# A change to a kernel

A Trainium2 kernel in Tile for eight cores. Each change is traced through the code before it is run; then its result is given, and at the end why.

## The inputs

From the reference program:

~~~python
kernel_name = 'mk_macaron_d1_jaxref_r8_faab82'
_drawn_inputs = setup_float32
def setup_float32(seed: int=0):
    np.random.seed(seed)
    _w = jnp.asarray
    def _L0_attn_setup():
        import jax, jax.numpy as jnp
        import numpy as np
        B, S, D = (2, 256, 256)
        H, HD = (16, 128)
        NEG_INF = -1e+30
        def _rope_tables(seq_len, head_dim):
            freqs = 1.0 / 10000.0 ** (np.arange(0, head_dim, 2, dtype=np.float32) / head_dim)
            pos = np.arange(seq_len, dtype=np.float32)
            ang = np.outer(pos, freqs)
            return (jnp.asarray(np.cos(ang)), jnp.asarray(np.sin(ang)))
        def _apply_rope(x, cos, sin):
            x1 = x[..., 0::2]
            x2 = x[..., 1::2]
            rx1 = x1 * cos - x2 * sin
            rx2 = x1 * sin + x2 * cos
            return jnp.stack([rx1, rx2], axis=-1).reshape(x.shape)
        key = jax.random.key(0)
        ks = jax.random.split(key, 5)
        scale = 1.0 / np.sqrt(D)
        return {'x': jax.random.normal(ks[0], (B, S, D), dtype=jnp.float32), 'Wq': jax.random.normal(ks[1], (D, H * HD), dtype=jnp.float32) * scale, 'Wk': jax.random.normal(ks[2], (D, H * HD), dtype=jnp.float32) * scale, 'Wv': jax.random.normal(ks[3], (D, H * HD), dtype=jnp.float32) * scale, 'Wo': jax.random.normal(ks[4], (H * HD, D), dtype=jnp.float32) * scale}
    _L0_attn_in = _L0_attn_setup()
    def _L0_ffn_setup():
        import jax, jax.numpy as jnp
        import numpy as np
        NUM_EXPERTS = 4
        key = jax.random.key(0)
        k1, k2, k3 = jax.random.split(key, 3)
        B, N, H = (8, 256, 256)
        E = NUM_EXPERTS
        I = H * 4 // E
        x = jax.random.normal(k1, (B, N, H), dtype=jnp.float32)
        gate_up_proj = jax.random.normal(k2, (E, H, 2 * I), dtype=jnp.float32) * 0.02
        down_proj = jax.random.normal(k3, (E, I, H), dtype=jnp.float32) * 0.02
        return {'x': x, 'gate_up_proj': gate_up_proj, 'down_proj': down_proj}
    _L0_ffn_in = _L0_ffn_setup()
    _d = {'L0_attn_x': _L0_attn_in['x'], 'L0_attn_Wq': _L0_attn_in['Wq'], 'L0_attn_Wk': _L0_attn_in['Wk'], 'L0_attn_Wv': _L0_attn_in['Wv'], 'L0_attn_Wo': _L0_attn_in['Wo'], 'L0_ffn_gate_up_proj': _L0_ffn_in['gate_up_proj'], 'L0_ffn_down_proj': _L0_ffn_in['down_proj']}
    _x0 = _d['L0_attn_x']
    _d['L0_attn_x'] = jax.random.normal(jax.random.fold_in(jax.random.key(0), 1), (4, 1024, 256), dtype=_x0.dtype)
    del _x0
    return _d
def setup_float32(seed=0):
    import zlib
    import numpy as np
    out = dict(_drawn_inputs(seed))
    spreads = {}
    factors = {'L0_ffn_gate_up_proj': 3.498, 'L0_ffn_down_proj': 3.497}
    for name, (base, spread) in spreads.items():
        noise = np.random.default_rng([zlib.crc32(name.encode()), seed]).standard_normal(out[name].shape)
        drawn = base * np.exp(spread * noise) if base else spread * noise
        out[name] = jnp.asarray(drawn.astype(out[name].dtype))
    for name, factor in factors.items():
        out[name] = (out[name] * factor).astype(out[name].dtype)
    return out
def setup_inputs():
    return {k: jnp.asarray(v).astype(jnp.bfloat16) for k, v in setup_float32(0).items()}
~~~

## The kernel

This version passes the check below.

~~~python
import contextlib
import numpy as np
import ml_dtypes
import concourse.bass as bass
from concourse import mybir
from concourse.replica_groups import get_cc_xor_peer_info
BF = mybir.dt.bfloat16
F32 = mybir.dt.float32
I32 = mybir.dt.int32
AF = mybir.ActivationFunctionType
OP = mybir.AluOpType
ET = mybir.EngineType
P = 128
S = 1024
D = 256
NH = 8
SCALE = 1.0 / np.sqrt(128.0)
EPS = 1e-5
GRAM = 2.0 ** -7
LIMIT = 78.0
def input_shard_spec():
    return {}
def _tables():
    freqs = 1.0 / 10000.0 ** (np.arange(0, P, 2, dtype=np.float32) / P)
    ang = np.outer(np.arange(S, dtype=np.float32), freqs)
    cos, sin = np.cos(ang).T, np.sin(ang).T
    c = np.repeat(cos, 2, axis=0)
    s = np.repeat(sin, 2, axis=0)
    s[0::2] *= -1.0
    return np.concatenate([c, s], axis=1).astype(ml_dtypes.bfloat16)
def _recompute(tc, ins, out, tab_d, id_d):
    nc = tc.nc
    x, wq, wk, wv, wo = (ins["L0_attn_" + n] for n in ("x", "Wq", "Wk", "Wv", "Wo"))
    gup, dnp = ins["L0_ffn_gate_up_proj"], ins["L0_ffn_down_proj"]
    with (
        tc.tile_pool(name="fc", bufs=1) as fc,
        tc.tile_pool(name="fw", bufs=2) as fw,
        tc.tile_pool(name="fs", bufs=2, space=bass.MemoryType.PSUM) as fs,
        tc.tile_pool(name="fm", bufs=2, space=bass.MemoryType.PSUM) as fm,
        tc.tile_pool(name="ft", bufs=2, space=bass.MemoryType.PSUM) as ft,
    ):
        def wide(shape):
            return fs.tile(shape, F32, name="fs", tag="fs")
        def mid(shape):
            return fm.tile(shape, F32, name="fm", tag="fm")
        ident = fc.tile([P, P], BF, name="f_ident")
        nc.gpsimd.dma_start(out=ident[:], in_=id_d[:, :])
        tab = fc.tile([P, 2, S], BF, name="f_tab")
        nc.gpsimd.dma_start(out=tab[:], in_=tab_d[:, :].rearrange("p (c s) -> p c s", c=2))
        gu = fc.tile([P, 4, 2, 512], BF, name="f_gu")
        dn = fc.tile([P, 4, 2, D], BF, name="f_dn")
        for e in range(4):
            nc.gpsimd.dma_start(out=gu[:, e], in_=gup[e, :, :].rearrange("(k p) f -> p k f", p=P))
            nc.gpsimd.dma_start(out=dn[:, e], in_=dnp[e, :, :].rearrange("(k p) f -> p k f", p=P))
        nhalf = fc.tile([P, 1], F32, name="f_nhalf")
        nc.gpsimd.memset(nhalf[:], -0.5)
        xs = fc.tile([P, 8, D], BF, name="f_xs")
        x1 = fc.tile([P, 8, D], F32, name="f_x1")
        ys = fc.tile([P, 8, D], BF, name="f_ys")
        h2T = fc.tile([P, 2, S], BF, name="f_h2T")
        qT = fc.tile([P, S], BF, name="f_qT")
        kT = fc.tile([P, S], BF, name="f_kT")
        v_sb = fc.tile([P, 8, P], BF, name="f_v")
        ctxT = fc.tile([P, S], BF, name="f_ctxT")
        mask = fc.tile([P, 8, S], BF, name="f_mask")
        nc.gpsimd.memset(mask[:], 0.0)
        for i in range(8):
            nc.gpsimd.affine_select(out=mask[:, i, :], in_=mask[:, i, :], pattern=[[-1, S]], compare_op=OP.is_ge, fill=-1e30, base=i * P, channel_multiplier=1)
        def norm_flip(src):
            st = fw.tile([P, 6], F32, name="f_st")
            mv = fw.tile([P, 2], F32, name="f_mv")
            nc.vector.bn_stats(out=st[:], in_=src)
            nc.vector.bn_aggr(out=mv[:], in_=st[:])
            rs = fw.tile([P, 1], F32, name="f_rs")
            nc.vector.tensor_scalar(out=rs[:], in0=mv[:, 1:2], scalar1=EPS, scalar2=None, op0=OP.add)
            nc.gpsimd.tensor_tensor(out=rs[:], in0=rs[:], in1=nhalf[:], op=OP.pow)
            h = fw.tile([P, D], BF, name="f_h")
            nc.vector.tensor_scalar(out=h[:], in0=src, scalar1=mv[:, 0:1], scalar2=rs[:], op0=OP.subtract, op1=OP.mult)
            ps = ft.tile([P, 2, P], BF, name="ft", tag="ft")
            for k in range(2):
                nc.tensor.transpose(out=ps[:, k, :], in_=h[:, k * P:(k + 1) * P], identity=ident[:])
            return ps
        def at(t, i):
            return t[:, bass.ds(i, 1), :].rearrange("p a d -> p (a d)")
        def ffn(src, dst):
            with tc.For_i(0, 4) as e:
                hT = fw.tile([P, 2, 256], BF, name="f_hT")
                for f in range(2):
                    nc.scalar.copy(out=hT[:, :, f * P:(f + 1) * P], in_=norm_flip(at(src, 2 * e + f))[:])
                g_ps = wide([P, 4, 256])
                for c in range(4):
                    for k in range(2):
                        nc.tensor.matmul(g_ps[:, c, :], lhsT=at(gu[:, :, k, c * P:(c + 1) * P], e), rhs=hT[:, k, :], start=(k == 0), stop=(k == 1))
                th = fw.tile([P, 2, 256], F32, name="f_th")
                nc.scalar.activation(th[:], g_ps[:, 0:2], AF.Tanh, scale=0.5)
                nc.vector.scalar_tensor_tensor(out=th[:], in0=th[:], scalar=1.0, in1=g_ps[:, 0:2], op0=OP.add, op1=OP.mult)
                it = fw.tile([P, 2, 256], BF, name="f_it")
                nc.vector.tensor_tensor(out=it[:], in0=g_ps[:, 2:4], in1=th[:], op=OP.mult)
                for f in range(2):
                    d_ps = mid([P, D])
                    for c in range(2):
                        nc.tensor.matmul(d_ps[:], lhsT=it[:, c, f * P:(f + 1) * P], rhs=at(dn[:, :, c, :], e), start=(c == 0), stop=(c == 1))
                    nc.vector.scalar_tensor_tensor(out=at(dst, 2 * e + f), in0=d_ps[:], scalar=0.25, in1=at(src, 2 * e + f), op0=OP.mult, op1=OP.add)
        with tc.For_i(0, 4) as b:
            xv = x[bass.ds(b, 1), :, :].rearrange("b (f p e) d -> e p (b f) d", f=2, e=4)
            ov = out[bass.ds(b, 1), :, :].rearrange("b (f p e) d -> e p (b f) d", f=2, e=4)
            for e in range(4):
                nc.gpsimd.dma_start(out=xs[:, 2 * e:2 * e + 2, :], in_=xv[e])
            ffn(xs, x1)
            hv = h2T[:].rearrange("p k (f q e) -> p k e f q", f=2, e=4)
            with tc.For_i(0, 4) as e:
                for f in range(2):
                    nc.vector.tensor_copy(out=hv[:, :, bass.ds(e, 1), f, :].rearrange("p k e q -> p k (e q)"), in_=norm_flip(at(x1, 2 * e + f))[:])
            with tc.For_i(0, 2048, P) as c0:
                wh = fw.tile([P, 3, 2, P], BF, name="f_wh")
                for n, w in enumerate((wq, wk, wv)):
                    nc.gpsimd.dma_start(out=wh[:, n], in_=w[:, bass.ds(c0, P)].rearrange("(k p) f -> p k f", p=P))
                woh = fw.tile([P, D], BF, name="f_woh")
                nc.gpsimd.dma_start(out=woh[:], in_=wo[bass.ds(c0, P), :])
                for n, dst in enumerate((qT, kT)):
                    qb = fw.tile([P, S], BF, name="f_qb")
                    for t in range(2):
                        ps = mid([P, 512])
                        for k in range(2):
                            nc.tensor.matmul(ps[:], lhsT=wh[:, n, k, :], rhs=h2T[:, k, t * 512:(t + 1) * 512], start=(k == 0), stop=(k == 1))
                        nc.scalar.copy(out=qb[:, t * 512:(t + 1) * 512], in_=ps[:])
                    qs = fw.tile([P, S], BF, name="f_qs")
                    a = qb[:].rearrange("(i two) f -> i two f", two=2)
                    s = qs[:].rearrange("(i two) f -> i two f", two=2)
                    nc.gpsimd.dma_start(out=s[:, 0], in_=a[:, 1])
                    nc.gpsimd.dma_start(out=s[:, 1], in_=a[:, 0])
                    nc.vector.tensor_tensor(out=qb[:], in0=qb[:], in1=tab[:, 0, :], op=OP.mult)
                    nc.vector.tensor_tensor(out=qs[:], in0=qs[:], in1=tab[:, 1, :], op=OP.mult)
                    nc.vector.tensor_tensor(out=dst[:], in0=qb[:], in1=qs[:], op=OP.add)
                for j in range(8):
                    ps = mid([P, P])
                    for k in range(2):
                        nc.tensor.matmul(ps[:], lhsT=h2T[:, k, j * P:(j + 1) * P], rhs=wh[:, 2, k, :], start=(k == 0), stop=(k == 1))
                    nc.scalar.copy(out=v_sb[:, j, :], in_=ps[:])
                with tc.For_i(0, 8) as i:
                    ps = wide([P, S])
                    for a in range(0, S, 512):
                        nc.tensor.matmul(ps[:, a:a + 512], lhsT=qT[:, bass.ds(i * P, P)], rhs=kT[:, a:a + 512], start=True, stop=True)
                    sc = fw.tile([P, S], F32, name="f_sc")
                    nc.vector.scalar_tensor_tensor(out=sc[:], in0=ps[:], scalar=float(SCALE), in1=at(mask, i), op0=OP.mult, op1=OP.add)
                    m = fw.tile([P, 1], F32, name="f_m")
                    nc.vector.reduce_max(out=m[:], in_=sc[:], axis=mybir.AxisListType.X)
                    nc.vector.tensor_scalar(out=m[:], in0=m[:], scalar1=-1.0, scalar2=None, op0=OP.mult)
                    pe = fw.tile([P, S], BF, name="f_pe")
                    l = fw.tile([P, 1], F32, name="f_l")
                    nc.scalar.activation(pe[:], sc[:], AF.Exp, bias=m[:], accum_out=l[:])
                    nc.vector.reciprocal(out=l[:], in_=l[:])
                    pT = fw.tile([P, 8, P], BF, name="f_pT")
                    for j in range(8):
                        tp = ft.tile([P, P], BF, name="ft", tag="ft")
                        nc.tensor.transpose(out=tp[:], in_=pe[:, j * P:(j + 1) * P], identity=ident[:])
                        nc.vector.tensor_copy(out=pT[:, j, :], in_=tp[:])
                    cps = mid([P, P])
                    for j in range(8):
                        nc.tensor.matmul(cps[:], lhsT=pT[:, j, :], rhs=v_sb[:, j, :], start=(j == 0), stop=(j == 7))
                    cx = fw.tile([P, P], BF, name="f_cx")
                    nc.vector.tensor_scalar(out=cx[:], in0=cps[:], scalar1=l[:], scalar2=None, op0=OP.mult)
                    tp = ft.tile([P, P], BF, name="ft", tag="ft")
                    nc.tensor.transpose(out=tp[:], in_=cx[:], identity=ident[:])
                    nc.scalar.copy(out=ctxT[:, bass.ds(i * P, P)], in_=tp[:])
                cv = ctxT[:].rearrange("p (f q e) -> p e f q", f=2, e=4)
                for e in range(4):
                    for f in range(2):
                        ps = mid([P, D])
                        nc.tensor.matmul(ps[:], lhsT=cv[:, e, f, :], rhs=woh[:], start=True, stop=True)
                        nc.vector.tensor_tensor(out=x1[:, 2 * e + f, :], in0=x1[:, 2 * e + f, :], in1=ps[:], op=OP.add)
            ffn(x1, ys)
            for e in range(4):
                nc.gpsimd.dma_start(out=ov[e], in_=ys[:, 2 * e:2 * e + 2, :])
def kernel(tc, ins, outs):
    nc = tc.nc
    out = outs[0]
    tab_d = nc.inline_tensor(_tables(), name="rope_tab")
    id_d = nc.inline_tensor(np.eye(P).astype(ml_dtypes.bfloat16), name="ident_tab")
    with tc.tile_pool(name="outer", bufs=1) as op_:
        flag = op_.tile([1, 1], I32, name="flag")
        _fast(tc, ins, out, tab_d, id_d, flag)
        bad = nc.values_load(flag[0:1, 0:1], min_val=0, max_val=1 << 17, skip_runtime_bounds_check_because="only compared with zero")
        with tc.If(bad > 0, preferred_fallthrough_block=False):
            _recompute(tc, ins, out, tab_d, id_d)
def _fast(tc, ins, out, tab_d, id_d, flag):
    nc = tc.nc
    x, wq, wk, wv, wo = (ins["L0_attn_" + n] for n in ("x", "Wq", "Wk", "Wv", "Wo"))
    gup, dnp = ins["L0_ffn_gate_up_proj"], ins["L0_ffn_down_proj"]
    with (
        tc.tile_pool(name="const", bufs=1) as cp,
        tc.tile_pool(name="work", bufs=2) as wp,
        tc.tile_pool(name="ptp", bufs=3) as ptp,
        tc.tile_pool(name="sps", bufs=2, space=bass.MemoryType.PSUM) as sp_,
        tc.tile_pool(name="mps", bufs=2, space=bass.MemoryType.PSUM) as mp_,
        tc.tile_pool(name="small", bufs=2, space=bass.MemoryType.PSUM) as smallp,
    ):
        def s_ps(shape, dtype=F32):
            return sp_.tile(shape, dtype, name="s", tag="s")
        def m_ps(shape, dtype=F32):
            return mp_.tile(shape, dtype, name="m", tag="m")
        def small(shape, dtype=F32):
            return smallp.tile(shape, dtype, name="small", tag="small")
        pid = nc.sync.partition_id()
        bidx = pid // 2
        par = pid % 2
        x_sb = cp.tile([P, 4, D], BF, name="x_sb")
        xb = x[bass.ds(bidx, 1), :, :].rearrange("b (k q e r) d -> e r q (b k) d", k=4, e=2, r=2)
        def xload(k0, k1):
            for e in range(2):
                nc.sync.dma_start(out=x_sb[e * 64:(e + 1) * 64, k0:k1, :], in_=xb[e, bass.ds(par, 1), :, k0:k1, :].rearrange("r q k d -> (r q) k d"))
        apid = nc.scalar.partition_id()
        apar = nc.scalar.snap(apid % 2)
        nc.scalar.dma_start(
            out=x_sb[64:128, 0:1, :],
            in_=x[bass.ds(apid // 2, 1), :, :].rearrange("b (k q e r) d -> e r q (b k) d", k=4, e=2, r=2)[1, bass.ds(apar, 1), :, 0:1, :].rearrange("r q k d -> (r q) k d"),
        )
        nc.sync.dma_start(out=x_sb[0:64, 0:1, :], in_=xb[0, bass.ds(par, 1), :, 0:1, :].rearrange("r q k d -> (r q) k d"))
        xload(1, 4)
        ident = cp.tile([P, P], BF, name="ident")
        nc.scalar.dma_start(out=ident[:], in_=id_d[:, :])
        gu2 = cp.tile([P, 2, 2, 512], BF, name="gu2")
        for e in range(2):
            nc.sync.dma_start(out=gu2[:, e], in_=gup[bass.ds(par + 2 * e, 1), :, :].rearrange("e (k p) f -> p (e k) f", p=P))
        dn2 = cp.tile([P, 2, 2, D], BF, name="dn2")
        for e in range(2):
            nc.sync.dma_start(out=dn2[:, e], in_=dnp[bass.ds(par + 2 * e, 1), :, :].rearrange("e (k p) f -> p (e k) f", p=P))
        wg = cp.tile([P, 2, 2, 256], BF, name="wg")
        for i, w in enumerate((wq, wk)):
            nc.sync.dma_start(out=wg[:, i], in_=w[:, bass.ds(pid * 256, 256)].rearrange("(k p) f -> p k f", p=P))
        wq_sb = cp.tile([P, 2, 1024], BF, name="wq_sb")
        wk_sb = cp.tile([P, 2, 1024], BF, name="wk_sb")
        wv_sb = cp.tile([P, 2, 1024], BF, name="wv_sb")
        for w_sb, w in ((wv_sb, wv), (wq_sb, wq), (wk_sb, wk)):
            nc.sync.dma_start(out=w_sb[:], in_=w[:, bass.ds(par * 1024, 1024)].rearrange("(k p) f -> p k f", p=P))
        tab = cp.tile([P, 2, S], BF, name="tab")
        nc.sync.dma_start(out=tab[:], in_=tab_d[:, :].rearrange("p (c s) -> p c s", c=2))
        wo_sb = cp.tile([P, NH, D], BF, name="wo_sb")
        vpar = nc.vector.partition_id() % 2
        v_own = nc.vector.snap(vpar)
        v_peer = nc.vector.snap(1 - vpar)
        early = cp.tile([P, 2], F32, name="early")
        nc.vector.memset(early[:, bass.ds(v_own, 1)], 0.0)
        nc.vector.memset(early[:, bass.ds(v_peer, 1)], 0.0)
        nhalf = cp.tile([P, 4], F32, name="nhalf")
        nc.gpsimd.memset(nhalf[:], -0.5)
        zero = cp.tile([P, 512], BF, name="zero")
        nc.vector.memset(zero[:], 0.0)
        warm = cp.tile([P, 4], F32, name="warm")
        nc.scalar.activation(warm[:], nhalf[:], AF.Silu)
        x1 = cp.tile([P, 4, D], F32, name="x1")
        hx = cp.tile([P, 4, D], BF, name="hx")
        hr = cp.tile([P, 4, D], BF, name="hr")
        h2T = [cp.tile([P, 2, 256], BF, name="h2T%d" % b) for b in range(4)]
        qT = cp.tile([P, NH, S], BF, name="qT")
        kT = cp.tile([P, NH, S], BF, name="kT")
        v_sb = cp.tile([P, 8, NH, 130], BF, name="v_sb")
        nc.gpsimd.memset(v_sb[:, :, :, 128:129], 1.0)
        ctxT = cp.tile([P, NH, S], BF, name="ctxT")
        rl = cp.tile([P, NH, 8], F32, name="rl")
        rbuf = cp.tile([P, 4, D], BF, name="rbuf")
        wsb = cp.tile([P, 4, D], BF, name="wsb")
        ybuf = cp.tile([P, 4, D], BF, name="ybuf")
        gbuf = cp.tile([P, 4, 8, D], BF, name="gbuf")
        nc.vector.memset(flag[:], 0)
        ones = cp.tile([P, P], BF, name="ones")
        peak = cp.tile([P, 8, 4], F32, name="peak")
        fscale = cp.tile([P, 1], F32, name="fscale")
        safe = cp.tile([P, 1], F32, name="safe")
        root32 = cp.tile([P, 4], F32, name="root32")
        nc.gpsimd.memset(root32[:], 1.0 / 32)
        tabg = cp.tile([P, 2, S], BF, name="tabg")
        nc.gpsimd.memset(ones[:], 1.0)
        def stats(src, n):
            st = wp.tile([P, n, 6], F32, name="st", tag="st%d" % n, bufs=4)
            mv = wp.tile([P, n, 2], F32, name="mv", tag="mv%d" % n, bufs=4)
            for k in range(n):
                nc.vector.bn_stats(out=st[:, k, :], in_=src[:, k, :])
            for k in range(n):
                nc.vector.bn_aggr(out=mv[:, k, :], in_=st[:, k, :])
            return mv
        def rstd(mv, n):
            rs = wp.tile([P, n], F32, name="rs", tag="rs%d" % n, bufs=4)
            nc.vector.tensor_scalar(out=rs[:], in0=mv[:, :, 1], scalar1=EPS, scalar2=None, op0=OP.add)
            nc.gpsimd.tensor_tensor(out=rs[:], in0=rs[:], in1=nhalf[:, :n], op=OP.pow)
            return [(mv[:, k, 0:1], rs[:, k:k + 1]) for k in range(n)]
        def apply(dst, src, ms, eng=nc.vector):
            eng.tensor_scalar(out=dst, in0=src, scalar1=ms[0], scalar2=ms[1], op0=OP.subtract, op1=OP.mult)
        def popcount(v):
            return bin(v).count("1")
        def peer(arm, xor):
            return get_cc_xor_peer_info(arm.logical, xor, node_id_4=arm.node_id_4)
        def send(cc, sem, arm, xor, dst, src):
            pi = peer(arm, xor)
            cc.remote_dma(dst, src, remote_sem=cc.sems[sem], pid=pi.peer_pid, routing_id=pi.peer_routing_id, dma_engine_mask=pi.peer_dma_mask)
        def swap(cc, sem, dst, src):
            for arm in tc.SwitchCoreId([ET.Pool], n=128):
                send(cc, sem, arm, 1, dst, src)
                cc.wait_inc(cc.sems[sem], popcount(peer(arm, 1).peer_dma_mask), acquire=[dst])
        def flip_in(h):
            ps = small([P, 2, P], BF)
            for k in range(2):
                nc.tensor.transpose(out=ps[:, k, :], in_=h[:, k * P:(k + 1) * P], identity=ident[:])
            return ps
        def ffn_up(hT):
            gu_ps = m_ps([P, 4, 2, 64])
            for c in range(4):
                for e in range(2):
                    for k in range(2):
                        nc.tensor.matmul(gu_ps[:, c, e, :], lhsT=gu2[:, e, k, c * P:(c + 1) * P], rhs=hT[:, k, e * 64:(e + 1) * 64], start=(k == 0), stop=(k == 1))
            return gu_ps
        def ffn_down(d_ps, it):
            for e in range(2):
                for c in range(2):
                    nc.tensor.matmul(d_ps[e * 64:(e + 1) * 64, :], lhsT=it[:, c, e, :], rhs=dn2[:, e, c, :], start=(c == 0), stop=(c == 1))
        def front(b, cc):
            src, dst = x_sb[:, b, :], x1[:, b, :]
            v = {}
            def ln_stats(o):
                v["st"] = wp.tile([P, 6], F32, name="st", tag="st", bufs=8)
                v["mv"] = wp.tile([P, 2], F32, name="mv", tag="mv", bufs=8)
                nc.vector.bn_stats(out=v["st"][:], in_=o)
                nc.vector.bn_aggr(out=v["mv"][:], in_=v["st"][:])
            def ln_eps():
                v["rs"] = wp.tile([P, 1], F32, name="rs", tag="rs", bufs=8)
                nc.vector.tensor_scalar(out=v["rs"][:], in0=v["mv"][:, 1:2], scalar1=EPS, scalar2=None, op0=OP.add)
            def ln_pow():
                nc.gpsimd.tensor_tensor(out=v["rs"][:], in0=v["rs"][:], in1=nhalf[:, :1], op=OP.pow)
            def ln_apply(o, eng=nc.vector):
                v["h"] = wp.tile([P, D], BF, name="h", tag="h", bufs=6)
                apply(v["h"][:], o, (v["mv"][:, 0:1], v["rs"][:]), eng)
            def t_flip():
                v["ps"] = flip_in(v["h"])
            def t_c():
                v["hT"] = wp.tile([P, 2, P], BF, name="hT", tag="hT", bufs=4)
                nc.scalar.copy(out=v["hT"][:], in_=v["ps"][:])
            def t_d():
                v["gu"] = ffn_up(v["hT"])
            def t_e():
                v["th"] = wp.tile([P, 2, 2, 64], F32, name="th1", tag="th1", bufs=4)
                nc.scalar.activation(v["th"][:], v["gu"][:, 0:2], AF.Silu)
            def t_f():
                v["it"] = wp.tile([P, 2, 2, 64], BF, name="it1", tag="it1", bufs=4)
                nc.vector.tensor_tensor(out=v["it"][:], in0=v["gu"][:, 2:4], in1=v["th"][:], op=OP.mult)
            def t_g():
                v["d"] = s_ps([P, D])
                ffn_down(v["d"], v["it"])
            def t_h():
                nc.vector.scalar_tensor_tensor(out=dst, in0=v["d"][:], scalar=0.5, in1=src, op0=OP.mult, op1=OP.add)
            def t_i():
                ln_stats(dst)
                ln_eps()
            def t_o():
                nc.scalar.copy(out=hx[:, b], in_=v["ps"][:].rearrange("p k q -> p (k q)"))
            def t_p():
                swap(cc, b, hr[:, b], hx[:, b])
            to = h2T[b][:].rearrange("p k (q e r) -> p r k e q", r=2, e=2)
            def t_q():
                nc.scalar.copy(out=to[:, bass.ds(apar, 1)].rearrange("p r k e q -> p (r k) e q"), in_=hx[:, b].rearrange("p (k e q) -> p k e q", k=2, e=2))
            def t_r():
                nc.vector.tensor_copy(out=to[:, bass.ds(v_peer, 1)].rearrange("p r k e q -> p (r k) e q"), in_=hr[:, b].rearrange("p (k e q) -> p k e q", k=2, e=2))
            return dict(
                S=lambda: (ln_stats(src), ln_eps()), R=ln_eps, P=ln_pow, a=lambda: ln_apply(src, nc.vector), b=t_flip, c=t_c, d=t_d, e=t_e, f=t_f, g=t_g,
                h=t_h, i=t_i, l=ln_pow, m=lambda: ln_apply(dst), n=t_flip, o=t_o, p=t_p, q=t_q, r=t_r,
            )
        def score_bound(cc):
            v = {}
            def gram(i):
                if i == 0:
                    v["g"] = small([P, 4, P])
                for h in range(2):
                    for k in range(2):
                        w = wg[:, i, k, h * P:(h + 1) * P]
                        nc.tensor.matmul(v["g"][:, 2 * i + h, :], lhsT=w, rhs=w, start=(k == 0), stop=(k == 1))
            def evac(n):
                v["a"] = wp.tile([P, 4, P], BF, name="gram", tag="gram", bufs=2)
                if n == 0:
                    nc.scalar.mul(out=v["a"][:], in_=v["g"][:], mul=GRAM)
                else:
                    nc.scalar.copy(out=v["a"][:], in_=v["g"][:])
            def square():
                v["g"] = small([P, 4, P])
                for n in range(4):
                    nc.tensor.matmul(v["g"][:, n, :], lhsT=v["a"][:, n, :], rhs=v["a"][:, n, :], start=True, stop=True)
            def square_elems():
                v["sq"] = wp.tile([P, 4, P], BF, name="gramsq", bufs=1)
                nc.scalar.activation(v["sq"][:], v["g"][:], AF.Square)
            def col_sums():
                v["c"] = small([P, 4])
                for n in range(4):
                    nc.tensor.matmul(v["c"][:, n:n + 1], lhsT=v["sq"][:, n, :], rhs=ones[:, 0:1], start=True, stop=True)
            def z0():
                v["cb"] = wp.tile([P, 4], BF, name="colsum", bufs=1)
                nc.vector.tensor_copy(out=v["cb"][:], in_=v["c"][:])
            def z1():
                v["t"] = small([P, 4])
                nc.tensor.matmul(v["t"][:], lhsT=ones[:], rhs=v["cb"][:], start=True, stop=True)
            def z2():
                v["r"] = wp.tile([P, 4], F32, name="root", bufs=1)
                nc.vector.tensor_scalar(out=v["r"][:], in0=v["t"][:], scalar1=2.0 ** -120, scalar2=None, op0=OP.max)
            def z3():
                nc.gpsimd.tensor_tensor(out=v["r"][:], in0=v["r"][:], in1=root32[:], op=OP.pow)
            def b0():
                cc.remote_dma_broadcast_einops(peak[:], v["r"][:], remote_sem=cc.sems[12], repeat="R p f -> S p R f")
            def c0():
                cc.wait_inc(cc.sems[12], 16, acquire=[peak[:]])
            def z4():
                mx = wp.tile([P, 2], F32, name="peakmax", bufs=1)
                nc.vector.tensor_reduce(out=mx[:], in_=peak[:].rearrange("p r (i h) -> p i r h", i=2), op=OP.max, axis=mybir.AxisListType.XY)
                nc.vector.tensor_tensor(out=safe[:], in0=mx[:, 0:1], in1=mx[:, 1:2], op=OP.mult)
                nc.vector.reciprocal(out=safe[:], in_=safe[:])
                nc.vector.tensor_scalar(out=safe[:], in0=safe[:], scalar1=float(LIMIT * GRAM / (1.04 * D * SCALE)), scalar2=1.0, op0=OP.mult, op1=OP.min)
                nc.vector.tensor_scalar(out=flag[:], in0=safe[0:1, :], scalar1=1.0, scalar2=None, op0=OP.is_lt)
                nc.vector.tensor_scalar(out=fscale[:], in0=safe[:], scalar1=float(SCALE), scalar2=None, op0=OP.mult)
            def t0():
                nc.vector.tensor_scalar(out=tabg[:], in0=tab[:], scalar1=safe[:], scalar2=None, op0=OP.mult)
            return dict(
                G0=lambda: gram(0), G1=lambda: gram(1), E0=lambda: evac(0), E1=lambda: evac(1), E2=lambda: evac(2), H0=square, H1=square, H2=square,
                U0=square_elems, Y0=col_sums, Z0=z0, Z1=z1, Z2=z2, Z3=z3, Z4=z4, B0=b0, C0=c0, T0=t0,
            )
        def proj_mm(h, t, i, qb, ev=True):
            w_sb = (wq_sb, wk_sb)[i]
            ps = m_ps([P, 512])
            for c in range(2):
                for k in range(2):
                    nc.tensor.matmul(ps[:, c * 256:(c + 1) * 256], lhsT=w_sb[:, k, h * P:(h + 1) * P], rhs=h2T[2 * t + c][:, k, :], start=(k == 0), stop=(k == 1))
            if ev:
                nc.scalar.copy(out=qb[:, i], in_=ps[:])
            return ps
        def qb_tile():
            return wp.tile([P, 2, 512], BF, name="qb", tag="qb", bufs=4)
        def rope_a(qb, t):
            qs = rope_swap(qb)
            return qs, rope_cos(qb, t)
        def rope_swap(qb):
            qs = wp.tile([P, 2, 512], BF, name="qs", tag="qs", bufs=4)
            a = qb[:].rearrange("(i two) c f -> i two c f", two=2)
            s = qs[:].rearrange("(i two) c f -> i two c f", two=2)
            nc.sync.dma_start(out=s[:, 0], in_=a[:, 1])
            nc.sync.dma_start(out=s[:, 1], in_=a[:, 0])
            return qs
        def rope_cos(qb, t, tab=tabg):
            cos = tab[:, 0:1, t * 512:(t + 1) * 512].broadcast_to([P, 2, 512])
            qc = wp.tile([P, 2, 512], BF, name="qc", tag="qc", bufs=3)
            nc.gpsimd.tensor_tensor(out=qc[:], in0=qb[:], in1=cos, op=OP.mult)
            return qc
        def rope_b(h, t, qs, qc, tab=tabg):
            sin = tab[:, 1:2, t * 512:(t + 1) * 512].broadcast_to([P, 2, 512])
            nc.vector.tensor_tensor(out=qs[:], in0=qs[:], in1=sin, op=OP.mult)
            for i, dst in enumerate((qT, kT)):
                nc.vector.tensor_tensor(out=dst[:, h, t * 512:(t + 1) * 512], in0=qc[:, i], in1=qs[:, i], op=OP.add)
        def proj_v(i, c, ev=True):
            ps = m_ps([P, 512])
            for k in range(2):
                nc.tensor.matmul(ps[:], lhsT=h2T[i // 2][:, k, (i % 2) * P:(i % 2 + 1) * P], rhs=wv_sb[:, k, c * 512:(c + 1) * 512], start=(k == 0), stop=(k == 1))
            if ev:
                v_evac(i, c, ps)
            return ps
        def v_evac(i, c, ps):
            eng = nc.scalar.copy if c else nc.vector.tensor_copy
            eng(out=v_sb[:, i, c * 4:c * 4 + 4, 0:128], in_=ps[:].rearrange("p (h d) -> p h d", d=P))
        mark = {}
        order = "A0 A1 A2 B0 A3 C0 A4 B1 A5 C1 A6 A7 B2 B3 C2 B4 B5 B6 B7 C3 C4 C5 C6 C7".split()
        items = [(int(o[1]), "AB".index(o[0])) for o in order if o[0] in "AB"]
        def raw(u):
            return (u.h, u.q0 // 512) in items[:4]
        class Unit:
            def __init__(self, h, q0, nt):
                self.h, self.q0, self.nt, self.t0 = h, q0, nt, q0 // P
                kt = list(range(self.t0 + nt))
                w = {j: min(nt, self.t0 + nt - j) * P for j in kt}
                groups, cur, tot = [], [], 0
                for j in kt:
                    if tot + w[j] > 1024:
                        groups.append(cur)
                        cur, tot = [], 0
                    cur.append(j)
                    tot += w[j]
                groups.append(cur)
                self.w, self.groups = w, groups[::-1]
                self.total = sum(w.values())
                self.off, self.col, self.pv, self.cx = 0, {}, None, None
            def start(self):
                self.pt = ptp.tile([P, 1920 + 128], BF, name="pt", tag="pt")
            def scores(self, g):
                h, pt, qe = self.h, self.pt, self.q0 + self.nt * P
                ps = s_ps([P, 1024])
                o, off = 0, self.off
                for j in self.groups[g]:
                    w = self.w[j]
                    mark["pe"] = nc.tensor.matmul(ps[:, o:o + w], lhsT=kT[:, h, j * P:(j + 1) * P], rhs=qT[:, h, qe - w:qe], start=True, stop=True).ins
                    self.col[j] = off + o + w - self.nt * P
                    o += w
                nc.scalar.activation(pt[:, off:off + o], ps[:, 0:o], AF.Exp, bias=-6.0, scale=fscale[:] if raw(self) else float(SCALE))
                dg = [j for j in self.groups[g] if j >= self.t0]
                for a in range(0, len(dg), 2):
                    j = dg[a]
                    step = self.w[j]
                    c0 = self.col[j] + (j - self.t0) * P
                    v = pt[:, c0:c0 + 2 * step].rearrange("p (a b) -> p a b", b=step)[:, :, 0:P]
                    nc.gpsimd.affine_select(out=v, in_=v, pattern=[[0, 2], [1, P]], compare_op=OP.is_ge, fill=0.0, base=0, channel_multiplier=-1)
                self.off += o
            def context(self, i):
                h = self.h
                i2, ii = divmod(i, 2)
                if i == 0:
                    self.cx = wp.tile([P, 4, P], BF, name="cx", tag="cx", bufs=3)
                if ii == 0:
                    self.pv = small([P, 2, 130])
                pv = self.pv
                js = list(range(self.t0 + i + 1))
                for n, j in enumerate(js):
                    c0 = self.col[j] + i * P
                    nc.tensor.matmul(pv[:, ii, 0:129], lhsT=self.pt[:, c0:c0 + P], rhs=v_sb[:, j, h, 0:129], start=(n == 0), stop=(n == len(js) - 1))
                if ii:
                    a = self.t0 + i2 * 2
                    r = rl[:, h, a:a + 2]
                    nc.vector.reciprocal(out=r, in_=pv[:, :, 128])
                    mark["dve"] = nc.vector.tensor_tensor(out=self.cx[:, i2 * 2:i2 * 2 + 2, :], in0=pv[:, :, 0:128], in1=r.unsqueeze(2).broadcast_to([P, 2, P]), op=OP.mult).ins
            def flip(self):
                tp = small([P, 4, P], BF)
                for i in range(self.nt):
                    nc.tensor.transpose(out=tp[:, i, :], in_=self.cx[:, i, :], identity=ident[:])
                nb = self.nt // 2
                nc.vector.tensor_copy(
                    out=ctxT[:, self.h, self.q0:self.q0 + self.nt * P].rearrange("p (b r e q) -> p b e r q", b=nb, r=2, e=2),
                    in_=tp[:, 0:self.nt].rearrange("p a f -> p (a f)").rearrange("p (b q e r) -> p b e r q", b=nb, r=2, e=2),
                )
        part = {}
        def wo_mm(b, h0, h1):
            po = m_ps([P, 2, D])
            for r in range(2):
                for h in range(h0, h1):
                    nc.tensor.matmul(po[:, r, :], lhsT=ctxT[:, h, b * 256 + r * P:b * 256 + (r + 1) * P], rhs=wo_sb[:, h, :], start=(h == h0), stop=(h == h1 - 1))
            own = po[:, bass.ds(v_own, 1), :].rearrange("p r d -> p (r d)")
            oth = po[:, bass.ds(v_peer, 1), :].rearrange("p r d -> p (r d)")
            if h1 < NH:
                po_o = wp.tile([P, D], F32, name="part_o", tag="part_o", bufs=1)
                po_p = wp.tile([P, D], F32, name="part_p", tag="part_p", bufs=1)
                nc.vector.tensor_copy(out=po_p[:], in_=oth)
                nc.vector.tensor_tensor(out=po_o[:], in0=own, in1=x1[:, b], op=OP.add)
                part[b] = (po_o, po_p)
                return
            ow = wp.tile([P, D], F32, name="ow", tag="ow", bufs=2)
            if b in part:
                po_o, po_p = part[b]
                nc.vector.tensor_tensor(out=wsb[:, b], in0=oth, in1=po_p[:], op=OP.add)
                nc.vector.tensor_tensor(out=ow[:], in0=own, in1=po_o[:], op=OP.add)
            else:
                nc.vector.tensor_copy(out=wsb[:, b], in_=oth)
                nc.vector.tensor_tensor(out=ow[:], in0=own, in1=x1[:, b], op=OP.add)
            part[b] = ow
        def post(b, cc):
            ow = part[b]
            swap(cc, 4 + b, rbuf[:, b], wsb[:, b])
            yield
            yield
            x2 = wp.tile([P, D], F32, name="x2", tag="x2", bufs=2)
            nc.vector.tensor_tensor(out=x2[:], in0=ow[:], in1=rbuf[:, b], op=OP.add)
            h3 = wp.tile([P, D], BF, name="h3", tag="h3", bufs=2)
            (ms,) = rstd(stats(x2[:].unsqueeze(1), 1), 1)
            yield
            if b < 2:
                yield
            apply(h3[:], x2[:], ms)
            yield
            ps = flip_in(h3)
            hT = wp.tile([P, 2, P], BF, name="hT3", tag="hT3", bufs=2)
            nc.scalar.copy(out=hT[:], in_=ps[:])
            yield
            gu_ps = ffn_up(hT)
            th = wp.tile([P, 2, 2, 64], F32, name="th", tag="th", bufs=2)
            nc.scalar.activation(th[:], gu_ps[:, 0:2], AF.Tanh, scale=0.5)
            nc.vector.scalar_tensor_tensor(out=th[:], in0=th[:], scalar=1.0, in1=gu_ps[:, 0:2], op0=OP.add, op1=OP.mult)
            it = wp.tile([P, 2, 2, 64], BF, name="it", tag="it", bufs=2)
            nc.vector.tensor_tensor(out=it[:], in0=gu_ps[:, 2:4], in1=th[:], op=OP.mult)
            yield
            d_ps = m_ps([P, D])
            ffn_down(d_ps, it)
            nc.vector.scalar_tensor_tensor(out=ybuf[:, b], in0=d_ps[:], scalar=0.25, in1=x2[:], op0=OP.mult, op1=OP.add)
            yield
            for arm in tc.SwitchCoreId([ET.Pool, ET.SP] + [ET.Activation] * (b == 3), n=128):
                me = arm.logical % 8
                send(cc, 8 + b, arm, me, gbuf[:, b, me, :], ybuf[:, b])
                if me == 0:
                    n = sum(popcount(get_cc_xor_peer_info(arm.logical ^ m, m, node_id_4=arm.node_id_4).peer_dma_mask) for m in range(8))
                    cc.wait_inc(cc.sems[8 + b], n, acquire=[gbuf[:, b]])
                    for e in range(2):
                        (nc.scalar if e and b == 3 else nc.sync).dma_start(
                            out=out[:, b * 256:(b + 1) * 256, :].rearrange("b (q e r) d -> e q b (r d)", e=2, r=2)[e],
                            in_=gbuf[e * 64:(e + 1) * 64, b].rearrange("q (b r) d -> q b (r d)", r=2),
                        )
            yield
        with tc.collective(replica_groups=[list(range(8))], shared_outs=[hr[:], rbuf[:], gbuf[:], peak[:]], sems=13) as cc:
            spec = dict(A=(0, 4), B=(512, 2), C=(768, 2))
            units = [Unit(int(o[1]), *spec[o[0]]) for o in order]
            use = [n for n, o in enumerate(order) if o[0] in "AB"]
            last = {k: max(n for n, o in enumerate(order) if o[0] == k) for k in "ABC"}
            pend = []
            state = dict(nproj=0)
            def project():
                n = state["nproj"]
                state["nproj"] += 1
                if n >= len(items):
                    return
                h, t = items[n]
                qb = qb_tile()
                yield
                for i in range(2):
                    proj_mm(h, t, i, qb)
                    yield
                pend.append((h, t, *rope_a(qb, t)))
            def rope_fin():
                if pend:
                    rope_b(*pend.pop(0))
            def run(g):
                for _ in g:
                    pass
            def v_tile(i):
                for c in range(2):
                    proj_v(i, c)
            seq = (
                "S0 P0 S1 a0 P1 S2 z z z z z b0 c0 a1 P2 S3 z z z z z d0 a2 b1 P3 e0 z b2 c1 f0 c2 z z z d1 a3 d2 e1 g0 f1 e2 b3 G0 h0 c3 G1 f2 g1 i0 E0 d3 h1 l0 H0 i1 "
                "e3 g2 E1 m0 l1 f3 z z n0 h2 H1 o0 m1 z g3 E2 i2 p0 n1 q0 h3 z H2 o1 l2 i3 q1 U0 p1 m2 r0 z z z z z z Y0 l3 n2 V01 Z0 o2 m3 q2 Z1 V00 p2 r1 W01 Z2 n3 "
                "W00 Z3 z J01 o3 q3 B0 z J00 K01 r2 p3 z J11 K00 z J10 D0 M0 K11 z J20 K10 r3 D1 z J21 K20 C0 M1 z J31 K21 Z4 T0 J30 D2 K31 N0 V41 K30 M2 D3 V40 W41 N1 "
                "V51 W40 M3 W51 N2 V50 V61 W50 W61 N3 V60 V71 W60 W71 V70 V21 W70 W21 V20 V31 W20 W31 V30 V11 W30 W11 V10 W10 "
            ).split()
            fr = [front(b, cc) for b in range(4)]
            bound = score_bound(cc)
            hold = {}
            def task(n):
                k, i = n[0], int(n[1]) if len(n) > 1 else 0
                if k == "z":
                    spin(1, 256)
                elif k == "V":
                    hold[n[1:]] = proj_v(i, int(n[2]), False)
                elif k == "W":
                    v_evac(i, int(n[2]), hold[n[1:]])
                elif k == "J":
                    hold["J" + n[1:]] = proj_mm(*items[i], int(n[2]), None, False)
                elif k == "K":
                    if "qb%d" % i not in hold:
                        hold["qb%d" % i] = qb_tile()
                    nc.scalar.copy(out=hold["qb%d" % i][:, int(n[2])], in_=hold["J" + n[1:]][:])
                elif k == "D":
                    hold["qs%d" % i] = rope_swap(hold["qb%d" % i])
                elif k == "M":
                    hold["qc%d" % i] = rope_cos(hold["qb%d" % i], items[i][1], tab if i < 4 else tabg)
                elif k == "N":
                    rope_b(*items[i], hold["qs%d" % i], hold["qc%d" % i], tab if i < 4 else tabg)
                elif k in "GEHUYZBCT":
                    bound[n]()
                else:
                    fr[i][k]()
            with tc.manual_schedule(engines={ET.PE, ET.Activation, ET.DVE, ET.Pool}):
                idle = s_ps([P, 1024])
                def spin(n, w):
                    for _ in range(n):
                        nc.tensor.matmul(idle[:, 0:w], lhsT=zero[:, 0:P], rhs=zero[:, 0:w], start=True, stop=True)
                spin(14, 512)
                for n in seq:
                    task(n)
            state["nproj"] = 4
            LEAD = 5
            vq = []
            posts = []
            def tick():
                with contextlib.ExitStack() as es:
                    for i in mark.values():
                        es.enter_context(tc.issue_after(i))
                    for p in list(posts):
                        try:
                            next(p)
                        except StopIteration:
                            posts.remove(p)
            prev = pprev = None
            for n, u in enumerate(units):
                if n == 4:
                    nc.sync.dma_start(out=wo_sb[:], in_=wo[bass.ds(par * 1024, 1024), :].rearrange("(h p) f -> p h f", p=P))
                pj = project() if state["nproj"] < len(use) and use[state["nproj"]] <= n + LEAD else iter(())
                next(pj, None)
                u.start()
                nctx = prev.nt if prev else 0
                per = max(1, nctx // 2)
                for g in range(2):
                    u.scores(g)
                    if g == 0 and pprev:
                        pprev.flip()
                    for i in range(g * per, min(nctx, (g + 1) * per)):
                        prev.context(i)
                        if i == g * per and g == 0:
                            rope_fin()
                    if g == 0 and not prev:
                        rope_fin()
                    next(pj, None)
                    if n >= 1 and vq:
                        proj_v(*vq.pop(0))
                    tick()
                next(pj, None)
                pprev, prev = prev, u
                if n == last['A'] + 2:
                    for b in range(2):
                        wo_mm(b, 0, NH)
                        posts.append(post(b, cc))
                if n == last['B'] + 2:
                    wo_mm(2, 0, NH)
                    posts.append(post(2, cc))
                if n == 23:
                    wo_mm(3, 0, 6)
            pprev.flip()
            for g in range(2):
                prev.context(g)
            prev.flip()
            while posts:
                tick()
            wo_mm(3, 6, NH)
            last = post(3, cc)
            next(last)
            idle2 = s_ps([P, 512])
            for _ in range(12):
                nc.tensor.matmul(idle2[:], lhsT=zero[:, 0:P], rhs=zero[:], start=True, stop=True)
            for _ in last:
                pass
~~~

## The check

Each version is built for the chip and then run in the instruction-level simulator with its race detector on. The run must end, and the outputs must be finite and agree with the reference within bounds. A version can fail by a data race, a semaphore race, a deadlock, NaN or inf, wrong values, a read of memory that it has not written, or a refusal by the build. The simulator fills memory that was never written with NaN and refuses most reads of bytes that still belong to an earlier tile. Tile gives a tile its slot at its first write; tiles of one tag take their slots in the order in which the code first writes them, while other ready work may be reordered; a deadlock over slots is found when the kernel is built. The race detector takes semaphore waits and drains, with what follows from them, as order. Queue order serves between TensorE's matmuls and transposes, except in the row-tile case below; on another engine it does not order a compute instruction's write after an earlier compute instruction's read, whatever the distance. It also counts as data races, when nothing orders them, two engines on one PSUM bank and 32-partition quadrant, reads included; two matmuls from different row tiles of one tiling mode into one bank and quadrant; and two Pool instructions in which different Q7 cores both read or both write the same 16 partitions, the cores being counted from each operand's start partition. A wait on an engine's compute instruction covers its earlier compute instructions. Most reads of SBUF or PSUM bytes last written under another tensor's name are refused, padding included.

## Change 1, to the kernel above

~~~diff
--- before.py
+++ after.py
@@ -463,7 +463,7 @@
         order = "A0 A1 A2 B0 A3 C0 A4 B1 A5 C1 A6 A7 B2 B3 C2 B4 B5 B6 B7 C3 C4 C5 C6 C7".split()
         items = [(int(o[1]), "AB".index(o[0])) for o in order if o[0] in "AB"]
         def raw(u):
-            return (u.h, u.q0 // 512) in items[:4]
+            return (u.h, u.q0 // 512) in items[:1]
         class Unit:
             def __init__(self, h, q0, nt):
                 self.h, self.q0, self.nt, self.t0 = h, q0, nt, q0 // P
@@ -645,9 +645,9 @@
                 elif k == "D":
                     hold["qs%d" % i] = rope_swap(hold["qb%d" % i])
                 elif k == "M":
-                    hold["qc%d" % i] = rope_cos(hold["qb%d" % i], items[i][1], tab if i < 4 else tabg)
+                    hold["qc%d" % i] = rope_cos(hold["qb%d" % i], items[i][1], tab if i < 1 else tabg)
                 elif k == "N":
-                    rope_b(*items[i], hold["qs%d" % i], hold["qc%d" % i], tab if i < 4 else tabg)
+                    rope_b(*items[i], hold["qs%d" % i], hold["qc%d" % i], tab if i < 1 else tabg)
                 elif k in "GEHUYZBCT":
                     bound[n]()
                 else:
~~~

### Trace

1. The diff, hunk by hunk.
 - `raw(u)`: `items[:4]` becomes `items[:1]`. This alters which units take `scale=fscale[:]` in the Exp activation and which take `float(SCALE)`.
 - `M` task: `tab if i < 4` becomes `tab if i < 1`. This alters the cosine operand of `rope_cos`, a Pool `tensor_tensor`, for i = 1, 2, 3, from tile `tab` to tile `tabg`.
 - `N` task: the same for the sine operand of `rope_b`, on the Vector engine.
 No PSUM bank, semaphore, pool tag or shape changes.

2. Values of `items`. The A and B entries of `order` begin A0 A1 A2 B0 A3, so items are (0,0), (1,0), (2,0), (0,1), (3,0). Before the change, A0, A1, A2, B0 and C0 (q0 = 768, 768 // 512 = 1, h = 0) were raw. Now only A0 is.

3. Do mixed scalings spoil the scores? `tabg` is `tab` times `safe`, applied to q and k alike, with `safe` capped at 1.0. B0 would use q and its own k chunk from `tabg`, and keys of t = 0 from `tab`, with scale `SCALE`. With `safe` = 1, `tabg` equals `tab` and `fscale` equals `SCALE`, so nothing differs. With `safe` < 1, `op0=OP.is_lt` sets `flag`, and `_recompute` rewrites the output. For the unscaled keys, q still carries one factor of `safe`, which is what `fscale` gave. Scaling closes as arithmetic, provided `tabg` holds its values when read.

4. Who writes `tabg`, and when? The allocation is `tabg = cp.tile([P, 2, S], BF, name="tabg")`; no memset or DMA of it appears in `_fast`. The only writer is `t0`: `nc.vector.tensor_scalar(out=tabg[:], in0=tab[:], scalar1=safe[:], ...)`, issued by token `T0`.

5. Token order in `seq`, around the moved reads: `J10 D0 M0 K11 z J20 K10 r3 D1 z J21 K20 C0 M1 z J31 K21 Z4 T0 J30 D2 K31 N0 V41 K30 M2 N... D3 ... N1 ... M3 ... N2 ... N3`. The loop `for n in seq: task(n)` emits in this order.
 - M0: i = 0, `0 < 1`, reads `tab`. Safe.
 - M1: i = 1, `1 < 1` is false, reads `tabg[:, 0:1, 0:512]` (items[1] = (1,0), t = 0).
 - T0 comes five tokens after M1: z, J31, K21, Z4, T0.
 - N0 uses `tab`; N1 comes after T0 and reads `tabg` legitimately.
 - M2 and M3 come after T0, so their reads follow the write.

6. Could anything make M1 run after T0? Dependencies are taken from the access history as the code emits it, so at M1 there is no earlier write of `tabg` to wait for. The dependency that does form runs the other way: T0's write must follow M1's read. The block is under `tc.manual_schedule(engines={ET.PE, ET.Activation, ET.DVE, ET.Pool})`, which fixes the order within Pool and within DVE; a reordering that would place T0 first is not on offer, because the write-after-read edge forbids it. C0, just before M1, is `cc.wait_inc(cc.sems[12], 16, acquire=[peak[:]])`; it delivers `peak`, not `tabg`. Z4, which makes `safe` from `peak`, is itself later than M1.

7. What does M1 then read? 512 cosine columns in each of 128 partitions, of a tile whose first write has not occurred. The tile has no written content under its name, and a slot is given only at the first write. The bytes are therefore unwritten (NaN fill) or not yet the tile's. If the read were let through, `qc1` = `qb1` times NaN would enter `rope_b(*items[1], ...)`, hence `qT` and `kT` of head 1, columns 0 to 511, then the A1 scores. That consequence comes later than the read.

8. Remaining places, briefly. The later items, i >= 4, go through `tabg` both before and after the change; the M and N tokens stop at 3 and the rest goes through `rope_a`, issued after `seq`. `qc` keeps `bufs=3` and `qs` keeps `bufs=4`; the rotation is untouched. `rope_cos` operands stay in SBUF, legal for Pool. `fscale` is written at Z4 before A0 reads it.

9. Weighing. The scaling change is harmless, but M1 is emitted before T0, the sole writer of `tabg`, on every core and every schedule. The forecast is a refused read of unwritten memory at M1; NaN further on is the second candidate, and a build refusal over a tile read before its first write the third.

Verdict before the run: it reads memory that it has not written, or goes out of bounds (chance of passing: 3 in 100).

### Result

The version read memory that it had not written, or went out of bounds.

~~~text
concourse.bass_interp.WorkerFailure: Worker process crashed during simulation: 1 (exit code 1), 2 (exit code 1), 3 (exit code 1), 4 (exit code 1), 5 (exit code 1), 6 (exit code 1), 7 (exit code 1), 8 (exit code 1)
Worker 1 raised RuntimeError: Attempt to read data for sbuf tensor tabg_180 (id: 42) accessed memory that's uninitialized
(The other workers' errors are in this exception's `raised`, and on stderr.)
~~~

## Trying a fix

Steps 5 to 7 found this fault: the message's uninitialized `tabg_180` is the `tabg` that `M1` reads through `rope_cos` before `T0`, its only writer. Worker 1's text is shown; all eight crashed. `M1` must follow `T0` and precede `N1`; moving it keeps the smaller raw set.

~~~diff
--- before.py
+++ after.py
@@ -623,5 +623,5 @@
                 "S0 P0 S1 a0 P1 S2 z z z z z b0 c0 a1 P2 S3 z z z z z d0 a2 b1 P3 e0 z b2 c1 f0 c2 z z z d1 a3 d2 e1 g0 f1 e2 b3 G0 h0 c3 G1 f2 g1 i0 E0 d3 h1 l0 H0 i1 "
                 "e3 g2 E1 m0 l1 f3 z z n0 h2 H1 o0 m1 z g3 E2 i2 p0 n1 q0 h3 z H2 o1 l2 i3 q1 U0 p1 m2 r0 z z z z z z Y0 l3 n2 V01 Z0 o2 m3 q2 Z1 V00 p2 r1 W01 Z2 n3 "
-                "W00 Z3 z J01 o3 q3 B0 z J00 K01 r2 p3 z J11 K00 z J10 D0 M0 K11 z J20 K10 r3 D1 z J21 K20 C0 M1 z J31 K21 Z4 T0 J30 D2 K31 N0 V41 K30 M2 D3 V40 W41 N1 "
+                "W00 Z3 z J01 o3 q3 B0 z J00 K01 r2 p3 z J11 K00 z J10 D0 M0 K11 z J20 K10 r3 D1 z J21 K20 C0 z J31 K21 Z4 T0 M1 J30 D2 K31 N0 V41 K30 M2 D3 V40 W41 N1 "
                 "V51 W40 M3 W51 N2 V50 V61 W50 W61 N3 V60 V71 W60 W71 V70 V21 W70 W21 V20 V31 W20 W31 V30 V11 W30 W11 V10 W10 "
             ).split()
~~~

`M1` now depends on `T0`, and `N1` still follows it. The `qc` first writes stay in the order 0, 1, 2, 3 on three slots, and `N0`, which frees the slot for `M3`, stays ahead of it. `T0` waits for `Z4` and its peaks, whose broadcast `B0` is emitted earlier, so no cycle forms. No space changes, and `fscale` is written at `Z4` before A0 uses it. A value fault hidden by the refused read is the small remaining risk. Chance of passing: 94 in 100.

The patched version passed the check.

The run confirms that `M1` directly after `T0` clears the refused read and that the reduced raw set passes the check; the patched version was not run on a chip. The patch cures the fault and keeps the whole change. Item 1's cosine multiply now waits until `safe` is known, which reading `tabg` requires. No other token reads `tabg` ahead of `T0`, so nothing else needs mending.

## Why change 1 failed

The deciding rule, that most reads of unwritten bytes are refused, comes from the check. For an SBUF tile such as `tabg`, a data dependency can tie a read only to earlier writes of it, and `M1` had none. Before the change `i < 4` gave items 0 to 3 the loaded `tab`, which protected it.

A chip would be harmed too (not run): nothing in the code puts the cosines into those bytes before `M1`, so head 1's `qT` and `kT`, columns 0 to 511, would be computed from leftover data.

The trace in hindsight. Step 5 decided it, with step 4, which names the only writer. One detail in step 5 is false: its token list "M2 N... D3" puts an N token between M2 and D3, whereas `seq` has `K30 M2 D3 V40 W41 N1`. The count of five tokens from M1 to T0 holds.

Step 6's "a reordering that would place T0 first is not on offer" rests on the write-after-read edge; `tc.manual_schedule` orders each engine by itself. The result settles step 7's doubt: the read was refused before NaN could spread, and no build refusal came first. The patched version passed, so neither later candidate showed there.

To carry over. When an operand is switched from a loaded table to one computed late in a hand-ordered schedule, find the computed tile's only writer and check that every token now reading it, for each index the condition moves, is emitted after that writer.
